# A change to a kernel

A Trainium2 kernel in Tile. Each change is traced through the code before it is run; then its result is given, and at the end why.

## The inputs

From the reference program:

~~~python
kernel_name = 'mk_adj_preln_d2_adj_64_8a1050'
~~~

The reference program's inputs, by name, type and shape:

~~~text
x: float32 [4096, 64]
adj: float32 [4096, 4096]
L0_gnn_weight: float32 [64, 64]
L0_gnn_bias: float32 [64]
L1_gnn_weight: float32 [64, 64]
L1_gnn_bias: float32 [64]
~~~

## The kernel

This version passes the check below. Parts that the changes do not touch are left out, as marked.

~~~python
import math
from contextlib import ExitStack
import numpy as np
import concourse.bass as bass
import concourse.tile as tile
from concourse import mybir
from concourse.masks import make_identity, make_lower_triangular
from concourse._compat import with_exitstack
F32 = mybir.dt.float32
BF16 = mybir.dt.bfloat16
F8 = mybir.dt.float8e4
AF = mybir.ActivationFunctionType
ALU = mybir.AluOpType
AX = mybir.AxisListType
PSUM = bass.MemoryType.PSUM
P = 128
LN_EPS = 1e-5
MIN_NORM = 1e-15
DEG_MIN = 1e-8
MAX_NEIGH = 100.0
CLIP2 = 2.0 * math.atanh(float(np.float32(1.0 - 1e-5)))
HALF_CLIP2 = float(np.float32(CLIP2 / 2.0))
CLIP2 = 2.0 * HALF_CLIP2
U_MIN = 2e-4
U_SLOPE = 2.0 * (2.0 / 3.0 - 8.0 / 15.0 * U_MIN)
Y_MIN = 2.0 ** -24
B_MIN = 1e-7
LN_SHIFT = 34
LN2 = math.log(2.0)
BIG = 128.0
W_SHIFT = 26
I32 = mybir.dt.int32
F8W = mybir.dt.float8e5
QB = 8
GRP = 16
CAND = 24
ELL = 8
EXTRA = 8
TAILW = CAND - ELL + EXTRA
SUB = 40
REST = 64
TB = 2
MAXT = 3
ROW1 = 4096.0
W8_SHIFT = 15
MAX_DEG = 30
TANH_LOW = 0.09
TANH_C = [-1 / 3, 2 / 15, -17 / 315, 62 / 2835, -1382 / 155925, 21844 / 6081075]
TANH_TOP = 20.0
# ... lines 50 to 60 left out
):
    nc = tc.nc
    N, D = x.shape
    NB = N // P
    SB = 4
    SW = SB * P
    NS = NB // SB
    DA = D + 2
    x_v = x.rearrange("(b p) c -> p b c", p=P)
    out_v = out.rearrange("(b p) c -> p b c", p=P)
    const = ctx.enter_context(tc.tile_pool(name="const", bufs=1))
    maskp = ctx.enter_context(tc.tile_pool(name="mask", bufs=1))
    vp = ctx.enter_context(tc.tile_pool(name="vp", bufs=1, space=bass.MemoryType.DRAM))
    nc.scalar.preload_act_table_set("natural_log_exp_and_others")
    ident = const.tile([P, P], F32, name="ident")
    make_identity(nc, ident)
    ones = const.tile([P, P], F32, name="ones")
    nc.vector.memset(ones, 1.0)
    shp_c = const.tile([P, 1], F32, name="shp_c")
    nc.vector.memset(shp_c, 0.5 * LN_SHIFT * LN2)
    shm_c = const.tile([P, 1], F32, name="shm_c")
    nc.vector.memset(shm_c, -0.5 * LN_SHIFT * LN2)
    low_c = const.tile([P, 1], F32, name="low_c")
    nc.vector.memset(low_c, U_SLOPE * U_MIN)
    one_deg = const.tile([P, D + 3], BF16, name="one_deg")
    nc.vector.memset(one_deg, 0.0)
    nc.vector.memset(one_deg[:, D + 2 : D + 3], 1.0)
    ident_b = const.tile([P, P], BF16, name="ident_b")
    nc.vector.tensor_copy(ident_b, ident)
    w0_sb = const.tile([D, D], F32, name="w0_sb")
    nc.scalar.dma_start(out=w0_sb, in_=w0)
    w1_sb = const.tile([D, D], F32, name="w1_sb")
    nc.scalar.dma_start(out=w1_sb, in_=w1)
    b0_sb = const.tile([P, D], F32, name="b0_sb")
    nc.scalar.dma_start(out=b0_sb, in_=b0.partition_broadcast(P))
    b1_sb = const.tile([P, D], F32, name="b1_sb")
    nc.scalar.dma_start(out=b1_sb, in_=b1.partition_broadcast(P))
    def cols(t, n=D):
        return t.unsqueeze(2).to_broadcast([t.shape[0], t.shape[1], n])
    def layernorm_relu(pool, xin, h, sq):
        mean = pool.tile([P, NB], F32, name="ln_mean")
        ve = pool.tile([P, NB], F32, name="ln_ve")
        r = pool.tile([P, NB], F32, name="ln_r")
        t = pool.tile([P, NB], F32, name="ln_t")
        nc.vector.tensor_reduce(mean, xin, AX.X, ALU.add)
        nc.vector.tensor_scalar(mean, mean, 1.0 / D, None, ALU.mult)
        nc.vector.tensor_tensor(h, xin, cols(mean), ALU.subtract)
        nc.scalar.activation(sq, h, AF.Square)
        nc.vector.tensor_reduce(ve, sq, AX.X, ALU.add)
# ... lines 110 to 115 left out
        nc.vector.tensor_tensor(r, r, t, ALU.mult)
        nc.vector.scalar_tensor_tensor(h, h, 0.0, cols(r), ALU.max, ALU.mult)
    masks = [maskp.tile([P, NB, SW], F8, name=f"mask{s}") for s in range(NS)]
    v_dram = vp.tile([N, D], F32, name="v_dram")
    with ExitStack() as l0:
        keep = l0.enter_context(tc.tile_pool(name="keep", bufs=1))
        hb = keep.tile([P, NB, DA + 1], F32, name="hb")
        lhs = keep.tile([DA, N], F32, name="lhs")
        bv = keep.tile([P, NB], F32, name="bv")
        ab = keep.tile([P, NB], F32, name="ab")
        rb = keep.tile([P, NB], F32, name="rb")
        sg = keep.tile([P, NB], F32, name="sg")
        nsg = keep.tile([P, NB], F32, name="nsg")
        kap = keep.tile([P, NB], F32, name="kap")
        with tc.tile_pool(name="prep", bufs=1) as prep, tc.tile_pool(
            name="prep_ps", bufs=2, space=PSUM
        ) as pps:
            xin = prep.tile([P, NB, D], F32, name="xin")
            nc.sync.dma_start(out=xin, in_=x_v)
            h = prep.tile([P, NB, D], F32, name="h")
            sq = prep.tile([P, NB, D], F32, name="sq")
            x2 = prep.tile([P, NB], F32, name="x2")
# ... lines 138 to 140 left out
            nc.vector.tensor_scalar(bv, x2, -1.0, 1.0, ALU.mult, ALU.add)
            nc.vector.tensor_scalar(ab, bv, -1.0, None, ALU.mult)
            nc.vector.scalar_tensor_tensor(ab, bv, B_MIN, ab, ALU.max, ALU.max)
            nc.vector.reciprocal(rb, ab)
            nc.vector.tensor_scalar(sg, bv, 0.0, 2.0, ALU.is_ge, ALU.mult)
            nc.vector.tensor_scalar(sg, sg, -1.0, None, ALU.add)
            nc.vector.tensor_scalar(nsg, sg, -HALF_CLIP2, None, ALU.mult)
            nc.vector.tensor_scalar(kap, bv, MIN_NORM, 0.5, ALU.max, ALU.mult)
            nc.vector.tensor_tensor(kap, kap, rb, ALU.mult)
            nc.vector.tensor_tensor(hb[:, :, 0:D], h, cols(rb), ALU.mult)
            nc.vector.tensor_tensor(hb[:, :, D : D + 1], x2.unsqueeze(2), rb.unsqueeze(2), ALU.mult)
            nc.vector.tensor_copy(hb[:, :, D + 1 : D + 2], rb.unsqueeze(2))
            nc.vector.memset(hb[:, :, DA : DA + 1], 0.0)
            for g in range(NS):
                tp = pps.tile([P, SW], F32, name="tp")
# ... lines 156 to 158 left out
        adjp = l0.enter_context(tc.tile_pool(name="adjp", bufs=4))
        work = l0.enter_context(tc.tile_pool(name="work", bufs=4))
        work3 = l0.enter_context(tc.tile_pool(name="work3", bufs=3))
        work2 = l0.enter_context(tc.tile_pool(name="work2", bufs=2))
        side = l0.enter_context(tc.tile_pool(name="side", bufs=2))
        fin = l0.enter_context(tc.tile_pool(name="fin", bufs=1))
        ps_u = l0.enter_context(tc.tile_pool(name="ps_u", bufs=2, space=PSUM))
        ps_a = l0.enter_context(tc.tile_pool(name="ps_a", bufs=2, space=PSUM))
        ps_g = l0.enter_context(tc.tile_pool(name="ps_g", bufs=2, space=PSUM))
        ps_m = l0.enter_context(tc.tile_pool(name="ps_m", bufs=2, space=PSUM))
        def group(s):
            hb2 = fin.tile([P, SB, DA], F32, name="hb2")
# ... lines 171 to 174 left out
            tp = ps_m.tile([P, SW], F32, name="mi")
            for k in range(SB):
                nc.tensor.transpose(tp[0:DA, bass.ts(k, P)], hb2[:, k, :], ident)
            rhs = side.tile([DA, SW], F32, name="rhs")
            nc.scalar.copy(rhs, tp[0:DA, :])
            sp = ps_m.tile([P, SW], F32, name="mi")
            for k in range(SB):
                dg = fin.tile([P, P], F32, name="dg")
# ... lines 183 to 185 left out
            sgb = side.tile([P, SW], BF16, name="sgb")
            nc.scalar.copy(sgb, sp)
            return {
                "rhs": rhs,
                "sgb": sgb,
                "g": ps_g.tile([P, SW], F32, name="g"),
            }
        def load(s, j):
            a_sb = adjp.tile([P, SB, P], F32, name="a_sb")
            nc.sync.dma_start(
                out=a_sb,
                in_=adj[bass.ts(s, SW), bass.ts(j, P)].rearrange("(b p) f -> p b f", p=P),
            )
            return a_sb
        def distance(t):
            j, gr = t["j"], t["gr"]
            u_ps = ps_u.tile([P, SW], F32, name="u_ps")
# ... lines 203 to 205 left out
            t["u"] = u = work.tile([P, SW], F32, name="u")
            t["q"] = q = work3.tile([P, SW], F32, name="q")
            t["d"] = d = work3.tile([P, SW], F32, name="d")
            t["r"] = r = work.tile([P, SW], F32, name="r")
# ... lines 210 to 216 left out
        def sum_roots(t):
            nc.gpsimd.tensor_tensor(t["u"], t["u"], t["q"], ALU.add)
        def arcsinh(t):
            nc.scalar.activation(t["u"], t["u"], AF.Ln, bias=1.0, scale=2.0)
        def clip(t):
            j, u, q = t["j"], t["u"], t["q"]
            nc.vector.tensor_scalar(
                q, t["gr"]["sgb"], nsg[:, j : j + 1], HALF_CLIP2, ALU.mult, ALU.add
            )
            nc.vector.scalar_tensor_tensor(u, u, CLIP2, q, ALU.min, ALU.max)
        def weigh_edges(t):
            nc.gpsimd.tensor_tensor(t["r"], t["u"], t["r"], ALU.mult)
            nc.gpsimd.tensor_tensor(t["r"], t["r"], t["d"], ALU.add)
        def transpose(t):
            a_ps = ps_a.tile([P, SW], BF16, name="a_ps")
            upper = t["a"].bitcast(BF16)
            for k in range(SB):
                nc.tensor.transpose(a_ps[:, bass.ts(k, P)], upper[:, k, 1 : 2 * P : 2], ident_b)
            nc.scalar.activation(masks[t["s"]][:, t["j"], :], a_ps, AF.Copy, saturate=False)
        def aggregate(t):
            s, j, r = t["s"], t["j"], t["r"]
            at = masks[s][:, j, :]
            g = t["gr"]["g"][0 : DA + 1, :]
            nc.tensor.matmul(g, lhsT=one_deg, rhs=at, start=(j == 0), stop=False)
            nc.vector.tensor_tensor(r, at, r, ALU.mult)
            nc.tensor.matmul(g, lhsT=hb[:, j, :], rhs=r, start=False, stop=(j == NB - 1))
        def finish(s, gr):
            bs = bass.ts(s, SB)
            gs = fin.tile([DA + 1, SW], F32, name="gs")
            nc.scalar.copy(gs, gr["g"][0 : DA + 1, :])
            gp = ps_m.tile([P, SW], F32, name="mi")
# ... lines 248 to 250 left out
            gc = fin.tile([P, SB, DA + 1], F32, name="gc")
            nc.vector.tensor_copy(gc, gpv)
            kd = fin.tile([P, SB], F32, name="kd")
            av = fin.tile([P, SB], F32, name="av")
            dt = fin.tile([P, SB], F32, name="dt")
            tmp = fin.tile([P, SB, D], F32, name="tmp")
# ... lines 257 to 259 left out
            nc.vector.reciprocal(kd, dt)
            nc.vector.tensor_tensor(kd, kd, kap[:, bs], ALU.mult)
            nc.vector.tensor_tensor(tmp, hb[:, bs, 0:D], gc[:, :, 0:D], ALU.mult)
            nc.vector.tensor_reduce(dt, tmp, AX.X, ALU.add)
            nc.vector.tensor_tensor(dt, dt, ab[:, bs], ALU.mult)
            nc.vector.tensor_tensor(
                av.unsqueeze(2), gc[:, :, D : D + 1], gc[:, :, D + 1 : D + 2], ALU.add
            )
            nc.vector.scalar_tensor_tensor(av, dt, -2.0, av, ALU.mult, ALU.add)
            nc.vector.tensor_tensor(av, av, ab[:, bs], ALU.mult)
            nc.vector.tensor_tensor(tmp, hb[:, bs, 0:D], cols(av), ALU.mult)
            agg = gc[:, :, 0:D]
            nc.vector.tensor_tensor(agg, agg, cols(bv[:, bs]), ALU.mult)
            nc.vector.tensor_tensor(tmp, agg, tmp, ALU.subtract)
            nc.vector.tensor_tensor(tmp, tmp, cols(kd), ALU.mult)
            tp = ps_m.tile([P, SW], F32, name="mi")
            for k in range(SB):
                nc.tensor.transpose(tp[0:D, bass.ts(k, P)], tmp[:, k, :], ident)
            at = fin.tile([DA + 1, SW], F32, name="gs")
            nc.scalar.copy(at[0:D, :], tp[0:D, :])
            tr = ps_m.tile([P, SW], F32, name="mi")
# ... lines 281 to 297 left out
        for n in range(len(tiles) + 3):
            if n < len(tiles):
                s, j = tiles[n]
                gr = group(s) if j == 0 else live[n - 1]["gr"]
                live[n] = {"s": s, "j": j, "gr": gr, "a": load(s, j)}
            with tc.manual_schedule():
# ... lines 304 to 320 left out
    l1 = ctx.enter_context(tc.tile_pool(name="l1", bufs=1))
    x1 = l1.tile([P, NB, D], F32, name="x1")
    sup = l1.tile([P, NB, 2 * D], BF16, name="sup")
    sup3 = l1.tile([P, NB, D], BF16, name="sup3")
    tri_f = l1.tile([P, P], F32, name="tri_f")
    make_lower_triangular(nc, tri_f, val=1.0, diag=False)
    nc.vector.scalar_tensor_tensor(tri_f, ident, -BIG, tri_f, ALU.mult, ALU.add)
    before = l1.tile([P, P], BF16, name="before")
    nc.vector.tensor_copy(before, tri_f)
    rest = l1.tile([P, P], BF16, name="rest")
    nc.vector.tensor_scalar(rest, tri_f, -1.0, 1.0, ALU.mult, ALU.add)
    w_c = l1.tile([P, 1], F32, name="w_c")
    nc.vector.memset(w_c, -(BIG + W_SHIFT) * LN2)
    pair = l1.tile([P, D], F32, name="pair")
    nc.vector.tensor_tensor(pair, ident[:, 0:D], ident[:, D : 2 * D], ALU.add)
    rows = l1.tile([P, NB], mybir.dt.int32, name="rows")
    nc.gpsimd.iota(rows, pattern=[[P, NB]], base=0, channel_multiplier=1)
    with tc.tile_pool(name="mid", bufs=1) as mid, tc.tile_pool(name="mid2", bufs=2) as mid2, tc.tile_pool(
        name="mid_ps", bufs=2, space=PSUM
    ) as mps:
        nc.sync.dma_start(out=x1, in_=x_v)
        h = mid.tile([P, NB, D], F32, name="h1")
        sq = mid.tile([P, NB, D], F32, name="sq1")
        vn = mid.tile([P, NB], F32, name="vn")
        th = mid.tile([P, NB], F32, name="th")
        v_all = mid.tile([P, NB, D], F32, name="v_all")
# ... lines 347 to 359 left out
        nc.vector.tensor_tensor(th, th, vn, ALU.mult)
        nc.vector.tensor_tensor(sq, v_all, cols(th), ALU.mult)
        nc.vector.tensor_tensor(x1, x1, sq, ALU.add)
        layernorm_relu(mid, x1, h, sq)
        for g in range(NS):
            bs = bass.ts(g, SB)
            tp = mps.tile([P, SW], F32, name="tp1")
            for k in range(SB):
                nc.tensor.transpose(tp[0:D, bass.ts(k, P)], h[:, g * SB + k, :], ident)
            ht = mid2.tile([D, SW], F32, name="ht")
            nc.scalar.copy(ht, tp[0:D, :])
            sp = mps.tile([P, SB, D], F32, name="sp1")
# ... lines 372 to 375 left out
            res = mid2.tile([P, SB, D], F32, name="res")
# ... lines 377 to 383 left out
    wk = ctx.enter_context(tc.tile_pool(name="wk", bufs=8))
    fk = ctx.enter_context(tc.tile_pool(name="fk", bufs=2))
    def write(s, o_ps, pool):
        bs = bass.ts(s, SB)
        ot = fk.tile([P, SW], F32, name="ot")
        nc.scalar.mul(ot, o_ps, 2.0**W_SHIFT)
        rp = pool.tile([P, SW], F32, name=f"t{s % 4}")
# ... lines 391 to 395 left out
        o_sb = fk.tile([P, SB, D], F32, name="o_sb")
        nc.vector.tensor_tensor(o_sb, rpv, x1[:, bs, :], ALU.add)
        nc.sync.dma_start(out=out_v[:, bs, :], in_=o_sb)
    for half in range(2):
        with tc.tile_pool(name=f"ps_t{half}", bufs=1, space=PSUM) as ps_t, tc.tile_pool(
            name=f"ps_o{half}", bufs=1, space=PSUM
        ) as ps_o:
            groups = range(half * 4, half * 4 + 4)
            t_ps = {s: ps_t.tile([P, SW], F32, name=f"t{s % 4}") for s in groups}
            o_ps = {s: ps_o.tile([P, SW], F32, name=f"o{s % 4}") for s in groups}
# ... lines 406 to 419 left out
            with tc.manual_schedule():
                prev = None
                for j in reversed(range(NB)):
# ... lines 423 to 434 left out
                    for s in groups:
                        ws[s] = wk.tile([P, SW], BF16, name="w")
# ... lines 437 to 462 left out
):
    nc = tc.nc
    N, D = x.shape
    NB = N // P
    NQ = NB // QB
    QR = QB * P
    DT = D + 1
    UC = 512
    NU = N // UC
    NG = N // GRP
    GB = P // GRP
    NSL = 2 * ELL + MAXT * TB
    SB = 4
    SW = SB * P
    x_v = x.rearrange("(b p) c -> p b c", p=P)
    out_v = out.rearrange("(b p) c -> p b c", p=P)
    dram = ctx.enter_context(tc.tile_pool(name="dram", bufs=1, space=bass.MemoryType.DRAM))
    tab_d = dram.tile([N, DT], F32, name="tab_d")
    hp_d = dram.tile([N, 3 * DT], BF16, name="hp_d")
    tl_d = [dram.tile([QB, P, TAILW], F32, name=f"tl_d{q}") for q in range(NQ)]
    ta_d = [dram.tile([P, SUB], F32, name=f"ta_d{q}") for q in range(NQ)]
    flag_d = dram.tile([1, 1], I32, name="flag_d")
    def by_rows(t):
        return t.rearrange("(b p) c -> p b c", p=P)
    with ExitStack() as fast:
        fast.enter_context(tc.block(name="lists", schedule_with_timeline_sim=True))
        const = fast.enter_context(tc.tile_pool(name="const", bufs=1))
        maskp = fast.enter_context(tc.tile_pool(name="mask", bufs=1))
        nc.scalar.preload_act_table_set("natural_log_exp_and_others")
        ident = const.tile([P, P], F32, name="ident")
        make_identity(nc, ident)
        ident_b = const.tile([P, P], BF16, name="ident_b")
        nc.vector.tensor_copy(ident_b, ident)
        shp_c = const.tile([P, 1], F32, name="shp_c")
        nc.vector.memset(shp_c, 0.5 * LN_SHIFT * LN2)
        shm_c = const.tile([P, 1], F32, name="shm_c")
        nc.vector.memset(shm_c, -0.5 * LN_SHIFT * LN2)
        w_c = const.tile([P, 1], F32, name="w_c")
        nc.vector.memset(w_c, (W8_SHIFT - BIG) * LN2)
        b0_sb = const.tile([P, D], F32, name="b0_sb")
        nc.scalar.dma_start(out=b0_sb, in_=b0.partition_broadcast(P))
        b1_sb = const.tile([P, D], F32, name="b1_sb")
        nc.scalar.dma_start(out=b1_sb, in_=b1.partition_broadcast(P))
        w0_sb = const.tile([D, D], F32, name="w0_sb")
        nc.scalar.dma_start(out=w0_sb, in_=w0)
        w1_sb = const.tile([D, D], F32, name="w1_sb")
        nc.scalar.dma_start(out=w1_sb, in_=w1)
        before = const.tile([P, P], BF16, name="before")
        rest = const.tile([P, P], BF16, name="rest_b")
        part_i = const.tile([P, 1], I32, name="part_i")
        nc.gpsimd.iota(part_i, pattern=[[0, 1]], base=0, channel_multiplier=1)
        grp_i = const.tile([P, 1], I32, name="grp_i")
        nc.vector.tensor_scalar(grp_i, part_i, 4, None, ALU.logical_shift_right)
        grp = const.tile([P, 1], F32, name="grp")
        nc.vector.tensor_copy(grp, grp_i)
        col8_i = const.tile([P, GB], I32, name="col8_i")
        nc.gpsimd.iota(col8_i, pattern=[[1, GB]], base=0, channel_multiplier=0)
        gm = const.tile([P, GB], F32, name="gm")
        nc.vector.tensor_scalar(gm, col8_i, grp, None, ALU.is_equal)
        pw_i = const.tile([P, 1], I32, name="pw_i")
# ... lines 523 to 525 left out
        pk = const.tile([P, GB], BF16, name="pk")
        nc.vector.tensor_scalar(pk, gm, pw_i.bitcast(F32), None, ALU.mult)
        gn = const.tile([1, 2 * NG], BF16, name="gn")
        ones_r = const.tile([1, P], BF16, name="ones_r")
        nc.vector.memset(ones_r, 1.0)
        ones_c = const.tile([P, 1], F32, name="ones_c")
        nc.vector.memset(ones_c, 1.0)
        row_b = const.tile([P, 1], F32, name="row_b")
        nc.vector.tensor_copy(row_b, part_i)
        nc.vector.tensor_scalar(row_b, row_b, ROW1, ROW1 - 1.0, ALU.mult, ALU.add)
        row128 = const.tile([P, P], F32, name="row128")
        full = const.tile([P, NQ, 6], F32, name="full")
        nc.vector.memset(full, 0.0)
        bv = const.tile([P, NB], F32, name="bv")
        kap = const.tile([P, NB], F32, name="kap")
        srb = const.tile([P, NB], F32, name="srb")
        deg = const.tile([P, NB], F32, name="deg")
        ell_v = const.tile([P, NB, ELL], F32, name="ell_v")
        ell_i = const.tile([P, NB, ELL], I32, name="ell_i")
        tail_i = const.tile([P, NB, TB], I32, name="tail_i")
        tail_r = const.tile([P, NB, TB], F32, name="tail_r")
        acc = const.tile([P, NB, D], F32, name="acc")
        nc.vector.memset(acc, 0.0)
        def cols(t, n=D):
            return t.unsqueeze(2).to_broadcast([t.shape[0], t.shape[1], n])
        def layernorm_relu(pool, xin, h, sq):
            nb = xin.shape[1]
            mean = pool.tile([P, nb], F32, name="ln_mean")
            ve = pool.tile([P, nb], F32, name="ln_ve")
            r = pool.tile([P, nb], F32, name="ln_r")
            t = pool.tile([P, nb], F32, name="ln_t")
            nc.vector.tensor_reduce(mean, xin, AX.X, ALU.add)
            nc.vector.tensor_scalar(mean, mean, 1.0 / D, None, ALU.mult)
            nc.vector.tensor_tensor(h, xin, cols(mean), ALU.subtract)
            nc.scalar.activation(sq, h, AF.Square)
            nc.vector.tensor_reduce(ve, sq, AX.X, ALU.add)
# ... lines 562 to 567 left out
            nc.vector.tensor_tensor(r, r, t, ALU.mult)
            nc.vector.scalar_tensor_tensor(h, h, 0.0, cols(r), ALU.max, ALU.mult)
        def tanh_over(pool, s):
            rn, n, th, p = (pool.tile(list(s.shape), F32, name=f"th_{k}") for k in "rntp")
# ... lines 572 to 594 left out
        masks = [maskp.tile([P, NB + 1, QR], F8, name=f"mask{q}") for q in range(NQ)]
        adjp = fast.enter_context(tc.tile_pool(name="adjp", bufs=4))
        lst = fast.enter_context(tc.tile_pool(name="lst", bufs=1))
        prep = fast.enter_context(tc.tile_pool(name="prep", bufs=1))
        late2 = masks[NQ - 2].bitcast(F32).rearrange("p b c -> p (b c)")[:, 16 * QR // 4 :]
        gn_i = late2[0:1, 0 : 2 * NG].bitcast(I32)
        nc.gpsimd.iota(gn_i, pattern=[[0, 2], [1, NG]], base=0, channel_multiplier=0)
        nc.vector.tensor_copy(gn, gn_i)
        row_i = late2[:, 2 * NG : 2 * NG + P].bitcast(I32)
        nc.gpsimd.iota(row_i, pattern=[[1, P]], base=1, channel_multiplier=0)
        nc.vector.tensor_copy(row128, row_i)
# ... lines 606 to 611 left out
        def part(at, n):
            return late[:, at : at + NB * n].rearrange("p (b c) -> p b c", c=n)
        xin = part(0, D)
        nc.sync.dma_start(out=xin, in_=x_v)
        tab = part(NB * D, DT)
        sq = part(NB * (D + DT), D)
        x2 = prep.tile([P, NB], F32, name="x2")
        ab = prep.tile([P, NB], F32, name="ab")
        sg = prep.tile([P, NB], F32, name="sg")
        h = tab[:, :, 1:DT]
        layernorm_relu(prep, xin, h, sq)
        nc.scalar.activation(sq, h, AF.Square)
        nc.vector.tensor_reduce(x2, sq, AX.X, ALU.add)
        nc.vector.tensor_scalar(bv, x2, -1.0, 1.0, ALU.mult, ALU.add)
        nc.vector.tensor_scalar(ab, bv, -1.0, None, ALU.mult)
        nc.vector.scalar_tensor_tensor(ab, bv, B_MIN, ab, ALU.max, ALU.max)
        nc.vector.reciprocal(ab, ab)
        nc.vector.tensor_scalar(kap, bv, MIN_NORM, 0.5, ALU.max, ALU.mult)
        nc.vector.tensor_tensor(kap, kap, ab, ALU.mult)
        nc.vector.tensor_scalar(sg, bv, 0.0, 2.0, ALU.is_ge, ALU.mult)
        nc.vector.scalar_tensor_tensor(srb, sg, -1.0, ab, ALU.add, ALU.mult)
        nc.vector.tensor_copy(tab[:, :, 0], srb)
        nc.sync.dma_start(out=by_rows(tab_d), in_=tab)
        hp = masks[NQ - 2].bitcast(BF16).rearrange("p b c -> p (b c)")[:, 0 : NB * 3 * DT]
        hp = hp.rearrange("p (b n c) -> p b n c", n=3, c=DT)
        for n in range(3):
            nc.vector.tensor_copy(hp[:, :, n, :], tab)
# ... lines 639 to 641 left out
        gp = fast.enter_context(tc.tile_pool(name="gp", bufs=2))
        blk = fast.enter_context(tc.tile_pool(name="blk", bufs=1))
        blk2 = fast.enter_context(tc.tile_pool(name="blk2", bufs=2))
        mid = fast.enter_context(tc.tile_pool(name="mid", bufs=1))
        ps_a = fast.enter_context(tc.tile_pool(name="ps_a", bufs=2, space=PSUM))
        ps_w = fast.enter_context(tc.tile_pool(name="ps_w", bufs=1, space=PSUM))
        ps_t = fast.enter_context(tc.tile_pool(name="ps_t", bufs=1, space=PSUM))
        ps_o = fast.enter_context(tc.tile_pool(name="ps_o", bufs=1, space=PSUM))
        ps_s = fast.enter_context(tc.tile_pool(name="ps_s", bufs=1, space=PSUM))
        ps_m = fast.enter_context(tc.tile_pool(name="ps_m", bufs=1, space=PSUM))
        EARLY = {"tail_rows":30,"differ":30,"weigh":30,"total":30,"total_tail":30,"ell_lists":30,"tail_split":20,"tail_first":20,"tail_second":20,"gather":30,"fetch":30}
        st = {}
        groups = [(0, 8), (8, 8), (16, 8), (24, 4), (28, 4)]
        def load(rb, n):
            a_ps = ps_a.tile([P, 2, SB, P], BF16, name="a_ps")
            for m in range(2):
                a_sb = adjp.tile([P, UC], F32, name="a_sb")
# ... lines 659 to 670 left out
        def pack(rb, n):
            q, b = divmod(rb, QB)
            if n == 0 and rb % 2 == 0:
                st["words"] = ps_w.tile([P, 2, NG], F32, name="words")
                nc.tensor.matmul(
                    st["words"].rearrange("p k g -> p (k g)"), lhsT=ones_r, rhs=gn,
                    start=True, stop=True,
                )
            words = st["words"]
            for j in range(2 * SB * n, 2 * SB * n + 2 * SB):
                nc.tensor.matmul(
# ... lines 682 to 688 left out
        def fetch_words(rb):
            st["wsb"] = lst.tile([P, 2, NG], F32, name="wsb")
            nc.scalar.copy(st["wsb"], st["words"])
        def search(rb):
            q, b = divmod(rb, QB)
            if b == 0:
                st["cand", q] = lst.tile([P, QB, CAND], F32, name="cand")
            src = st["wsb"][:, rb % 2, :]
            for r in range(CAND // 8):
                top = st["cand", q][:, b, r * 8 : r * 8 + 8]
                nc.vector.max(out=top, in_=src)
                if r < CAND // 8 - 1:
                    nc.vector.match_replace(
                        out=src, in_to_replace=top, in_values=src, imm_value=0.0
                    )
        def ell_lists(rb):
            q, b = divmod(rb, QB)
            w = st["cand", q][:, b : b + 2, 0:ELL]
            r2 = slice(rb, rb + 2)
            ci = lst.tile([P, 2, ELL], I32, name="ci2")
            e = lst.tile([P, 2, ELL], I32, name="e2")
            kk = lst.tile([P, 2, ELL], F32, name="kk2")
            t = lst.tile([P, 2, ELL], F32, name="t2")
            nc.vector.tensor_copy(ci, w)
            nc.vector.tensor_scalar(
                ci, ci, NG - 1, 4, ALU.bitwise_and, ALU.logical_shift_left
            )
            nc.vector.tensor_scalar(e, w.bitcast(I32), 23, None, ALU.logical_shift_right)
            nc.vector.tensor_scalar(kk, e, -134.0, None, ALU.add)
            nc.vector.tensor_tensor(t, kk, ci, ALU.add)
            nc.vector.scalar_tensor_tensor(ell_v[:, r2], kk, 0.0, t, ALU.is_gt, ALU.mult)
            nc.vector.tensor_scalar(ell_i[:, r2], ell_v[:, r2], -1.0, 0.0, ALU.add, ALU.max)
        def tail_split(q):
            cand = st["cand", q]
            fl = full[:, q, :]
            bs = bass.ts(q, QB)
            nc.vector.tensor_reduce(fl[:, 0:1], cand[:, :, CAND - 1], AX.X, ALU.max)
            nc.vector.tensor_scalar(fl[:, 0:1], fl[:, 0:1], 1.0 / NG, None, ALU.mult)
            NC = QB * CAND
            scr = mid.tile([P, 6 * NC], F32, name="scr")
            gf, e, p = (scr[:, n * NC : (n + 1) * NC].bitcast(I32) for n in range(3))
            v3 = scr[:, 3 * NC :].rearrange("p (a n b) -> p a n b", a=QB, n=3)
            w = cand.rearrange("p a b -> p (a b)")
            nc.vector.tensor_copy(gf, w)
            nc.vector.tensor_scalar(
                gf, gf, NG - 1, 4, ALU.bitwise_and, ALU.logical_shift_left
            )
            kk = e.bitcast(F32)
            t = p.bitcast(F32)
            for n in range(3):
                wi = w.bitcast(I32)
                nc.vector.tensor_scalar(p, wi, 0x7F800000, None, ALU.bitwise_and)
                nc.vector.tensor_scalar(e, wi, 23, None, ALU.logical_shift_right)
                nc.vector.tensor_tensor(w, w, p.bitcast(F32), ALU.subtract)
                nc.vector.tensor_scalar(kk, e, -134.0, None, ALU.add)
                nc.vector.tensor_tensor(t, kk, gf, ALU.add)
                nc.vector.scalar_tensor_tensor(
                    v3[:, :, n, :],
                    kk.rearrange("p (a b) -> p a b", a=QB),
                    0.0,
                    t.rearrange("p (a b) -> p a b", a=QB),
# ... lines 750 to 754 left out
            ex = lst.tile([P, QB, EXTRA], F32, name="ex")
# ... lines 756 to 760 left out
            tl = lst.tile([P, QB, TAILW], F32, name="tl")
            NL = CAND - ELL
            first = v3[:, :, 0, ELL:CAND]
            for dst, v in ((tl[:, :, 0:NL], first), (tl[:, :, NL:TAILW], ex)):
                nc.vector.tensor_scalar(dst, v, row_b, None, ALU.add)
# ... lines 766 to 772 left out
        def tail_first(q):
            ti = lst.tile([P, 8 * TAILW], F32, name="ti")
# ... lines 775 to 777 left out
            ta = lst.tile([P, SUB], F32, name="ta")
# ... lines 779 to 786 left out
            tac = lst.tile([P, 4, SUB // 4], F32, name="tac")
            nc.vector.tensor_copy(tac, ta.rearrange("p (m k) -> p k m", k=4))
            nc.sync.dma_start(out=ta_d[q], in_=tac.rearrange("p k m -> p (k m)"))
        def tail_second(q):
            M = SUB // 4
            GW = P // 8
            tb_i = lst.tile([4 * QB, GW * M], F32, name="tb_i")
# ... lines 794 to 799 left out
            tb = lst.tile([4 * QB, REST], F32, name="tb")
# ... lines 801 to 808 left out
            lt = lst.tile([32, REST], F32, name="lt")
            nc.vector.transpose(lt, tb)
            lv = lt.rearrange("p (s t n b) -> p s n b t", s=2, t=TB, n=2)
            li = lst.tile([P, QB, TB], I32, name="li")
# ... lines 813 to 820 left out
        def fetch(u):
            rb = u["ell"]
            u["hi"] = hi = blk2.tile([P, 2, D], F32, name="hi")
            nc.scalar.dma_start(out=hi, in_=by_rows(tab_d)[:, rb : rb + 2, 1:DT])
            if u["tail"]:
                t0, nt = u["tail"]
                u["hr"] = hr = blk2.tile([P, MAXT, 3 * DT], BF16, name="hr")
                nc.scalar.dma_start(out=hr[:, 0:nt, :], in_=by_rows(hp_d)[:, t0 : t0 + nt, :])
        def gather(u):
            rb = u["ell"]
            g = u["g"] = gp.tile([P, NSL, DT], F32, name="g")
            idx = [ell_i[:, rb + b, s : s + 1] for b in range(2) for s in range(ELL)]
            if u["tail"]:
                t0, nt = u["tail"]
                idx += [tail_i[:, t0 + b, t : t + 1] for b in range(nt) for t in range(TB)]
            for k, i in enumerate(idx):
# ... lines 837 to 841 left out
                )
            u["ns"] = len(idx)
        def tail_rows(u):
            if not u["tail"]:
                return
            t0, nt = u["tail"]
            nb = nt * TB
            oh = u["oh"] = blk.tile([P, MAXT * TB, P], BF16, name="oh")
            row = tail_r[:, t0 : t0 + nt].rearrange("p b t -> p (b t)")
            nc.vector.tensor_tensor(
                oh[:, 0:nb],
                row128.unsqueeze(1).to_broadcast([P, nb, P]),
                cols(row, P),
                ALU.is_equal,
            )
            mp = ps_m.tile([P, MAXT * TB, P], BF16, name="mi")
            for k in range(nb):
                nc.tensor.transpose(mp[:, k, :], oh[:, k, :], ident_b)
            mt = blk.tile([P, MAXT * TB, P], BF16, name="mt")
            nc.scalar.copy(mt[:, 0:nb], mp[:, 0:nb])
            sel = u["sel"] = ps_s.tile([P, MAXT * TB, DT], F32, name="sel")
            for k in range(nb):
                for n in range(3):
                    nc.tensor.matmul(
                        sel[:, k, :],
                        lhsT=mt[:, k, :],
                        rhs=u["hr"][:, k // TB, n * DT : n * DT + DT],
                        start=(n == 0),
                        stop=(n == 2),
                    )
        E2 = 2 * ELL
        def differ(u):
            g, rb, ns = u["g"], u["ell"], u["ns"]
            d = u["d"] = blk.tile([P, NSL, DT], F32, name="d")
            nc.vector.tensor_tensor(
                d[:, 0:E2, 0:D].rearrange("p (b s) c -> p b s c", b=2),
                g[:, 0:E2, 1:DT].rearrange("p (b s) c -> p b s c", b=2),
                u["hi"].unsqueeze(2).to_broadcast([P, 2, ELL, D]),
                ALU.subtract,
            )
            w = u["w"] = blk.tile([P, NSL], F32, name="w")
            nc.vector.tensor_tensor(
                w[:, 0:E2].rearrange("p (b s) -> p b s", b=2),
                g[:, 0:E2, 0].rearrange("p (b s) -> p b s", b=2),
                srb[:, rb : rb + 2].unsqueeze(2).to_broadcast([P, 2, ELL]),
                ALU.mult,
            )
            if ns > E2:
                sel = u["sel"][:, 0 : ns - E2]
                nc.vector.tensor_tensor(
                    d[:, E2:ns, 0:D], g[:, E2:ns, 1:DT], sel[:, :, 1:DT], ALU.subtract
                )
                nc.vector.tensor_tensor(w[:, E2:ns], g[:, E2:ns, 0], sel[:, :, 0], ALU.mult)
            rj = u["rj"] = blk.tile([P, NSL], F32, name="rj")
            gj = g[:, 0:ns, 0]
            nc.vector.scalar_tensor_tensor(rj[:, 0:ns], gj, -1.0, gj, ALU.mult, ALU.max)
            nc.scalar.activation(g[:, 0:ns, 1:DT], d[:, 0:ns, 0:D], AF.Square)
        def weigh(u, stage):
            d, ns = u["d"], u["ns"]
            if stage == 0:
                for n in ("u", "q_", "r", "dd", "s2"):
                    u[n] = blk.tile([P, NSL], F32, name=n)
            w, rj, uu, qq, r, dd, s2 = (
                u[n][:, 0:ns] for n in ("w", "rj", "u", "q_", "r", "dd", "s2")
            )
            if stage == 0:
                d2 = d[:, 0:ns, D]
                nc.vector.tensor_reduce(d2, u["g"][:, 0:ns, 1:DT], AX.X, ALU.add)
                nc.vector.tensor_tensor(w, w, d2, ALU.mult)
                nc.vector.scalar_tensor_tensor(uu, w, -1.0, w, ALU.mult, ALU.max)
                nc.vector.tensor_scalar(dd, uu, U_MIN, -U_SLOPE, ALU.min, ALU.mult)
                nc.vector.tensor_scalar(uu, uu, U_MIN, None, ALU.max)
                nc.vector.tensor_scalar(s2, w, 0.0, 2.0, ALU.is_ge, ALU.mult)
                nc.vector.scalar_tensor_tensor(qq, s2, -1.0, uu, ALU.add, ALU.add)
                nc.vector.scalar_tensor_tensor(qq, qq, Y_MIN, uu, ALU.max, ALU.mult)
                nc.scalar.activation(qq, qq, AF.Ln, scale=2.0 ** -LN_SHIFT)
                nc.scalar.activation(r, qq, AF.Exp, bias=shm_c, scale=-0.5)
                nc.scalar.activation(qq, qq, AF.Exp, bias=shp_c, scale=0.5)
                nc.vector.tensor_scalar(s2, s2, -HALF_CLIP2, CLIP2, ALU.mult, ALU.add)
            elif stage == 1:
                nc.vector.tensor_tensor(uu, uu, qq, ALU.add)
                nc.scalar.activation(uu, uu, AF.Ln, bias=1.0, scale=2.0)
            else:
                nc.vector.scalar_tensor_tensor(uu, uu, CLIP2, s2, ALU.min, ALU.max)
                nc.vector.tensor_tensor(r, uu, r, ALU.mult)
                nc.vector.scalar_tensor_tensor(r, dd, U_SLOPE * U_MIN, r, ALU.add, ALU.add)
                nc.vector.tensor_tensor(r, r, rj, ALU.mult)
        def total(u):
            d, rb, ns, r, s = u["d"], u["ell"], u["ns"], u["r"], u["g"]
            q, b = divmod(rb, QB)
            if b == 0:
                st["y", q] = blk2.tile([P, QB, DT], F32, name="y")
            if ns > E2:
                t0, nt = u["tail"]
                mr = blk.tile([P, MAXT * TB, P], F32, name="mr")
                nc.vector.tensor_tensor(
                    mr[:, 0 : nt * TB], u["oh"][:, 0 : nt * TB], cols(r[:, E2:ns], P), ALU.mult
                )
                ag = u["ag"] = ps_s.tile([P, MAXT * TB, DT], F32, name="sel")
                for k in range(nt * TB):
                    nc.tensor.matmul(
                        ag[:, k // TB, :], lhsT=mr[:, k, :], rhs=d[:, E2 + k, :],
                        start=(k % TB == 0), stop=(k % TB == TB - 1),
                    )
            re = r[:, 0:E2]
            nc.vector.scalar_tensor_tensor(
                re, ell_v[:, rb : rb + 2].rearrange("p b s -> p (b s)"), 0.0, re,
                ALU.is_gt, ALU.mult,
            )
            nc.vector.tensor_tensor(s[:, 0:E2], d[:, 0:E2], cols(re, DT), ALU.mult)
            sv = s[:, 0:E2].rearrange("p (b s) c -> p b s c", b=2)
            for n in (4, 2, 1):
                dst = sv[:, :, 0:n] if n > 1 else st["y", q][:, b : b + 2, :].unsqueeze(2)
                nc.vector.tensor_tensor(dst, sv[:, :, 0:n], sv[:, :, n : 2 * n], ALU.add)
        def total_tail(u):
            if u["tail"]:
                t0, nt = u["tail"]
                q, b = divmod(t0, QB)
                y = st["y", q][:, b : b + nt, :]
                nc.vector.tensor_tensor(y, y, u["ag"][:, 0:nt], ALU.add)
        def product(m, src, w_sb, dst):
            for g in range(src.shape[1] // SB):
                pool, name = (ps_a, "a_ps") if m else (ps_o, "o")
                tp = pool.tile([P, SW], F32, name=name)
                for k in range(SB):
                    nc.tensor.transpose(tp[0:D, bass.ts(k, P)], src[:, g * SB + k, :], ident)
                ht = mid.tile([D, SW], F32, name="ht")
                nc.scalar.copy(ht, tp[0:D, :])
                sp = pool.tile([P, SB, D], F32, name=name)
# ... lines 971 to 975 left out
        def middle(m, stage):
            b0, nb = groups[m]
            bs = slice(b0, b0 + nb)
            y = st["y", b0 // QB][:, b0 % QB : b0 % QB + nb, :]
            v = y[:, :, 0:D]
            if stage == 0:
                scr = mid.tile([P, 6 * QB * CAND], F32, name="scr")
                hq, xq = (
                    scr[:, n * nb * D : (n + 1) * nb * D].rearrange("p (b c) -> p b c", b=nb)
                    for n in range(2)
                )
                st["hq"], st["xq"] = hq, xq
                nc.sync.dma_start(out=hq, in_=by_rows(tab_d)[:, bs, 1:DT])
                nc.sync.dma_start(out=xq, in_=x_v[:, bs, :])
                kd = mid.tile([P, QB], F32, name="kd")[:, 0:nb]
                ka = mid.tile([P, QB], F32, name="ka")[:, 0:nb]
                nc.vector.tensor_scalar(kd, deg[:, bs], DEG_MIN, None, ALU.max)
                nc.vector.reciprocal(kd, kd)
                nc.vector.tensor_tensor(kd, kd, kap[:, bs], ALU.mult)
                nc.vector.tensor_tensor(ka, kd, bv[:, bs], ALU.mult)
                nc.vector.tensor_tensor(kd, kd, y[:, :, D], ALU.mult)
                nc.vector.tensor_tensor(v, v, cols(ka), ALU.mult)
                nc.vector.tensor_tensor(hq, hq, cols(kd), ALU.mult)
                nc.vector.tensor_tensor(v, v, hq, ALU.subtract)
            elif stage == 1:
                hq = st["hq"]
                def add_b0(g, sp):
                    nc.vector.tensor_tensor(
                        hq[:, bass.ts(g, SB), :],
                        sp,
                        b0_sb.unsqueeze(1).to_broadcast([P, SB, D]),
                        ALU.add,
                    )
                product(m, v, w0_sb, add_b0)
            elif stage == 2:
                hq, xq = st["hq"], st["xq"]
                vn = mid.tile([P, QB], F32, name="vn")[:, 0:nb]
                nc.scalar.activation(v, hq, AF.Square)
                nc.vector.tensor_reduce(vn, v, AX.X, ALU.add)
                th = tanh_over(mid, vn)
                nc.vector.tensor_tensor(hq, hq, cols(th), ALU.mult)
                nc.vector.tensor_tensor(xq, xq, hq, ALU.add)
                layernorm_relu(mid, xq, hq, v)
            else:
                hq, xq = st["hq"], st["xq"]
                sup = st["sup", m] = blk2.tile([P, QB, 3 * D], BF16, name="sup")
                def split(g, sp):
                    gs = bass.ts(g, SB)
                    res = v[:, gs, :]
                    nc.vector.tensor_copy(res, sp)
                    for n in range(3):
                        part = sup[:, gs, n * D : n * D + D]
                        nc.vector.tensor_copy(part, res)
                        if n < 2:
                            nc.vector.tensor_tensor(res, res, part, ALU.subtract)
                product(m, hq, w1_sb, split)
                nc.vector.tensor_tensor(
                    xq, xq, b1_sb.unsqueeze(1).to_broadcast([P, nb, D]), ALU.add
                )
                nc.vector.tensor_tensor(acc[:, bs, :], acc[:, bs, :], xq, ALU.add)
        def ranks(p, j):
            if j == NB - 1:
                st["t", p] = ps_t.tile([P, 2, SW], F32, name="t")
            t = st["t", p]
            if j < NB - 1:
                for n in range(2):
# ... lines 1042 to 1058 left out
        def collect(m, p, n):
            b0, nb = groups[m]
            pool, name = (ps_a, "a_ps") if m and n % 2 else (ps_o, "o")
            o = pool.tile([P, 2, 3 * D], F32, name=name)
            for k in range(2):
                for j in range(nb):
                    nc.tensor.matmul(
                        o[:, k, :],
                        lhsT=masks[p].bitcast(F8W)[:, b0 + j + 1, bass.ts(2 * n + k, P)],
                        rhs=st["sup", m][:, j, :],
                        start=(j == 0),
                        stop=(j == nb - 1),
                    )
            red = blk2.tile([P, 2, D], F32, name="red")
# ... lines 1073 to 1077 left out
                a, red.rearrange("p k c -> p (k c)"), 2.0**-W8_SHIFT, a, ALU.mult, ALU.add
            )
        def write(p, n):
            b = p * QB + n * SB
            nc.sync.dma_start(out=out_v[:, b : b + SB, :], in_=acc[:, b : b + SB, :])
        plan = []
        def at(when, fn, *args):
            plan.append((when, len(plan), fn, args))
        T0, TL = 6.0, 10.0
        def loaded(rb):
            return T0 + TL * (rb + 1)
        for rb in range(NB):
            for n in range(NU // 2):
                t = T0 + TL * (rb + n / 4)
                at(t, load, rb, n)
                at(t + TL / 4 * 1.3, pack, rb, n)
            if rb % 2:
                at(loaded(rb) + 1.0, fetch_words, rb)
                at(loaded(rb) + 2.0, search, rb - 1)
                at(loaded(rb) + 4.2, search, rb)
                at(loaded(rb) + 5.0, ell_lists, rb - 1)
        for q in range(NQ):
            t = loaded(q * QB + QB - 1) + 6.0
            at(t, tail_split, q)
            at(t + 12.0, tail_first, q)
            at(t + 20.0, tail_second, q)
        tails = {4: (0, 3), 5: (3, 3), 6: (6, 2)}
        for q in range(1, NQ):
            for n, (b, m) in enumerate(((0, 3), (3, 3), (6, 2))):
                tails[4 + 3 * q + n] = (q * QB + b, m)
        units = [{"ell": 2 * n, "tail": tails.get(n)} for n in range(NB // 2)]
        t = 46.0
        u_fetch = 0.0
        SH = 6.0
        ready, todo = {}, []
        for n, u in enumerate(units):
            start = max(t, loaded(u["ell"] + 1) + 6.0)
            took = 1.26 * (E2 + (u["tail"][1] * TB if u["tail"] else 0))
            t = start + took
            at(u_fetch, fetch, u)
            at(start, gather, u)
            z = start + SH
            u_fetch = z + 3.0
            at(z, tail_rows, u)
            at(z + 1.0, differ, u)
# ... lines 1123 to 1129 left out
            todo = []
            for m, (g0, nb) in enumerate(groups):
                if u["tail"] and m not in ready and g0 + nb <= sum(u["tail"]):
                    todo += [(m, z0) for z0 in (1.5, 4.5, 5.5, 7.5)]
                    ready[m] = t + 30.0
        for k, (m, z0) in enumerate(todo):
            at(z + 9.0 + z0, middle, m, k % 4)
        made = {}
        t = loaded(QB - 1) + 4.0
        for p in range(NQ):
            t = max(t, loaded(p * QB + QB - 1) + 4.0)
            for j in reversed(range(NB)):
                at(t, ranks, p, j)
# ... lines 1143 to 1163 left out
        fm = mid.tile([P, 1], F32, name="fm")
        nc.vector.tensor_reduce(fm, full, AX.XY, ALU.max)
        nc.vector.tensor_scalar(fm, fm, 1.0, None, ALU.is_ge)
        fp = ps_m.tile([P, 1], F32, name="mi")
        nc.tensor.matmul(fp[0:1, :], lhsT=fm, rhs=ones_c, start=True, stop=True)
        fi = mid.tile([1, 1], I32, name="fi")
# ... lines 1170 to 1174 left out
_INS = ["x", "adj", "L0_gnn_weight", "L0_gnn_bias", "L1_gnn_weight", "L1_gnn_bias"]
def kernel(**inputs):
# ... lines 1177 to 1180 left out
    for name in _INS:
        a = np.ascontiguousarray(inputs[name])
        arrays[f"in_{name}"] = a
        args.append(
            nc.dram_tensor(f"in_{name}", a.shape, mybir.dt.from_np(a.dtype), kind="ExternalInput").ap()
        )
    args.append(nc.dram_tensor("out_0", (4096, 64), F32, kind="ExternalOutput").ap())
# ... lines 1188 to 1192 left out
~~~

## The check

Each version is built for the chip and then run in the instruction-level simulator with its race detector on. The run must end, and the outputs must be finite and agree with the reference within bounds. A version can fail by a data race, a semaphore race, a deadlock, NaN or inf, wrong values, a read of memory that it has not written, or a refusal by the build. The simulator fills memory that was never written with NaN and refuses most reads of bytes that still belong to an earlier tile. Tile gives a tile its slot at its first write; tiles of one tag take their slots in the order in which the code first writes them, while other ready work may be reordered; a deadlock over slots is found when the kernel is built.

## Change 1, to the kernel above

~~~diff
--- before.py
+++ after.py
@@ -627,7 +627,6 @@
         nc.vector.scalar_tensor_tensor(ab, bv, B_MIN, ab, ALU.max, ALU.max)
         nc.vector.reciprocal(ab, ab)
         nc.vector.tensor_scalar(kap, bv, MIN_NORM, 0.5, ALU.max, ALU.mult)
-        nc.vector.tensor_tensor(kap, kap, ab, ALU.mult)
         nc.vector.tensor_scalar(sg, bv, 0.0, 2.0, ALU.is_ge, ALU.mult)
         nc.vector.scalar_tensor_tensor(srb, sg, -1.0, ab, ALU.add, ALU.mult)
         nc.vector.tensor_copy(tab[:, :, 0], srb)
@@ -701,14 +700,14 @@
                     nc.vector.match_replace(
                         out=src, in_to_replace=top, in_values=src, imm_value=0.0
                     )
-        def ell_lists(rb):
+        def ell_lists(rb, nb):
             q, b = divmod(rb, QB)
-            w = st["cand", q][:, b : b + 2, 0:ELL]
-            r2 = slice(rb, rb + 2)
-            ci = lst.tile([P, 2, ELL], I32, name="ci2")
-            e = lst.tile([P, 2, ELL], I32, name="e2")
-            kk = lst.tile([P, 2, ELL], F32, name="kk2")
-            t = lst.tile([P, 2, ELL], F32, name="t2")
+            w = st["cand", q][:, b : b + nb, 0:ELL]
+            r2 = slice(rb, rb + nb)
+            ci = lst.tile([P, 4, ELL], I32, name="ci4")[:, 0:nb]
+            e = lst.tile([P, 4, ELL], I32, name="e4")[:, 0:nb]
+            kk = lst.tile([P, 4, ELL], F32, name="kk4")[:, 0:nb]
+            t = lst.tile([P, 4, ELL], F32, name="t4")[:, 0:nb]
             nc.vector.tensor_copy(ci, w)
             nc.vector.tensor_scalar(
                 ci, ci, NG - 1, 4, ALU.bitwise_and, ALU.logical_shift_left
@@ -893,8 +892,8 @@
                 )
                 nc.vector.tensor_tensor(w[:, E2:ns], g[:, E2:ns, 0], sel[:, :, 0], ALU.mult)
             rj = u["rj"] = blk.tile([P, NSL], F32, name="rj")
-            gj = g[:, 0:ns, 0]
-            nc.vector.scalar_tensor_tensor(rj[:, 0:ns], gj, -1.0, gj, ALU.mult, ALU.max)
+            wn = w[:, 0:ns]
+            nc.vector.scalar_tensor_tensor(rj[:, 0:ns], wn, -1.0, wn, ALU.mult, ALU.max)
             nc.scalar.activation(g[:, 0:ns, 1:DT], d[:, 0:ns, 0:D], AF.Square)
         def weigh(u, stage):
             d, ns = u["d"], u["ns"]
@@ -907,8 +906,7 @@
             if stage == 0:
                 d2 = d[:, 0:ns, D]
                 nc.vector.tensor_reduce(d2, u["g"][:, 0:ns, 1:DT], AX.X, ALU.add)
-                nc.vector.tensor_tensor(w, w, d2, ALU.mult)
-                nc.vector.scalar_tensor_tensor(uu, w, -1.0, w, ALU.mult, ALU.max)
+                nc.vector.tensor_tensor(uu, rj, d2, ALU.mult)
                 nc.vector.tensor_scalar(dd, uu, U_MIN, -U_SLOPE, ALU.min, ALU.mult)
                 nc.vector.tensor_scalar(uu, uu, U_MIN, None, ALU.max)
                 nc.vector.tensor_scalar(s2, w, 0.0, 2.0, ALU.is_ge, ALU.mult)
@@ -927,7 +925,7 @@
                 nc.vector.scalar_tensor_tensor(r, dd, U_SLOPE * U_MIN, r, ALU.add, ALU.add)
                 nc.vector.tensor_tensor(r, r, rj, ALU.mult)
         def total(u):
-            d, rb, ns, r, s = u["d"], u["ell"], u["ns"], u["r"], u["g"]
+            d, rb, ns, r = (u[k] for k in ("d", "ell", "ns", "r"))
             q, b = divmod(rb, QB)
             if b == 0:
                 st["y", q] = blk2.tile([P, QB, DT], F32, name="y")
@@ -948,8 +946,8 @@
                 re, ell_v[:, rb : rb + 2].rearrange("p b s -> p (b s)"), 0.0, re,
                 ALU.is_gt, ALU.mult,
             )
-            nc.vector.tensor_tensor(s[:, 0:E2], d[:, 0:E2], cols(re, DT), ALU.mult)
-            sv = s[:, 0:E2].rearrange("p (b s) c -> p b s c", b=2)
+            nc.vector.tensor_tensor(d[:, 0:E2], d[:, 0:E2], cols(re, DT), ALU.mult)
+            sv = d[:, 0:E2].rearrange("p (b s) c -> p b s c", b=2)
             for n in (4, 2, 1):
                 dst = sv[:, :, 0:n] if n > 1 else st["y", q][:, b : b + 2, :].unsqueeze(2)
                 nc.vector.tensor_tensor(dst, sv[:, :, 0:n], sv[:, :, n : 2 * n], ALU.add)
@@ -1083,19 +1081,21 @@
         plan = []
         def at(when, fn, *args):
             plan.append((when, len(plan), fn, args))
-        T0, TL = 6.0, 10.0
+        T0, TL, TLOAD = 6.0, 10.0, 8.0
         def loaded(rb):
             return T0 + TL * (rb + 1)
         for rb in range(NB):
             for n in range(NU // 2):
-                t = T0 + TL * (rb + n / 4)
+                t = T0 + TLOAD * (rb + n / 4)
                 at(t, load, rb, n)
-                at(t + TL / 4 * 1.3, pack, rb, n)
+                at(t + TLOAD / 4 * 1.3, pack, rb, n)
             if rb % 2:
                 at(loaded(rb) + 1.0, fetch_words, rb)
                 at(loaded(rb) + 2.0, search, rb - 1)
                 at(loaded(rb) + 4.2, search, rb)
-                at(loaded(rb) + 5.0, ell_lists, rb - 1)
+                nl = 2 if rb < 4 else 4
+                if (rb + 1) % nl == 0:
+                    at(loaded(rb) + 5.0, ell_lists, rb + 1 - nl, nl)
         for q in range(NQ):
             t = loaded(q * QB + QB - 1) + 6.0
             at(t, tail_split, q)
~~~

### Trace

1. The diff in order.
 - Prep: drops `nc.vector.tensor_tensor(kap, kap, ab, ALU.mult)`, so `kap` (const) loses the factor 1/|bv|.
 - `ell_lists(rb, nb)`: handles `nb` blocks; the `lst` tags become `ci4`, `e4`, `kk4`, `t4` of [P, 4, ELL], sliced to `nb`.
 - `differ`: `rj` is now |w| instead of |g[..., 0]|.
 - `weigh` stage 0: `uu` = `rj * d2`; `w` keeps its value.
 - `total`: the products and the tree sum go in place into `d` instead of `g`.
 - Plan: `TLOAD` = 8.0 paces `load` and `pack`, while `loaded()` keeps `TL` = 10.0. From rb = 4 on, `ell_lists` is planned once per four blocks.

2. Does dropping the factor from `kap` change the result? `ab` holds 1/|bv| after the `reciprocal`, and `srb` is that with a sign. For ELL slots `w` is `g[..., 0] * srb[rb]`; for tail slots it is `g[..., 0] * sel[:, :, 0]`, with `sel` selecting the row's table entry. So |w| = 1/|b_i| · 1/|b_j|, and `r * rj` gains 1/|b_i|. In `middle`, `v` is scaled by `ka` (from `kap`), and `hq` by `kd * y[:, :, D]`; both are linear in `y`. The removed factor returns exactly once through `y`. The algebra agrees.

3. Does the sign test survive? `s2` tested `w * d2`; now it tests `w`. d2 is a sum of squares, so signs agree except at d2 = 0 with w < 0. That needs equal rows with opposite signs of `bv`, which is not consistent as equal rows have equal `bv`. For an empty tail entry with a zero one-hot row, `sel` is 0, so `w` and `rj` are 0 and `uu` becomes `U_MIN`: finite.

4. Is `rj` read before it is written? `differ` writes `w[:, 0:E2]`, and `w[:, E2:ns]` if ns > E2, then `rj[:, 0:ns]`, all on the vector engine with semaphores from Tile. `weigh` reads it later. All three operands are F32 in SBUF from partition 0. Closed.

5. Does the in-place sum in `total` harm the tail matmuls? They read `d[:, E2 + k, :]`, slots 16 and up. The new write covers slots 0 to 15, so the bytes are disjoint. Each tree step writes 0:n from the same 0:n plus n:2n, so output and first input coincide exactly. The Square read of `d` on the scalar engine precedes in trace order, and Tile orders the later write after it. Column D of `d` was filled by the `tensor_reduce`. Closed.

6. Does the `ell_lists` body stay in bounds? rb = 1 gives (0, 2), rb = 3 gives (2, 2), rb = 5 fails (5 + 1) % 4, rb = 7 gives (4, 4), rb = 11 gives (8, 4), rb = 31 gives (28, 4). For (4, 4), q = 0, b = 4, and `cand` is sliced 4:8 of 8. Every block 0 to 31 is covered once. Tile growth is 4 · 64 = 256 bytes per partition.

7. When does each call fall in the plan? The entries are `(when, len(plan), fn, args)`, with a tie-breaker. The lines that replay the plan are left out. In append order all `search` calls would precede all `tail_split` calls. Replay by `when` is what the times serve. `EARLY` gives 30 to both `ell_lists` and `gather`, so it does not swap that pair.

8. Does `fetch_words` still see its own words? NU = 8, so n runs 0 to 3. `pack(2, 0)` is now at 6 + 16 + 2.6 = 24.6; earlier it was 6 + 20 + 3.25 = 29.25. `fetch_words(1)` is at loaded(1) + 1 = 27. So `pack(2, 0)`, with rb % 2 == 0, replaces `st["words"]` by a new tile before `fetch_words(1)` copies `st["words"]`. `pack(2, 1)` at 26.6 is also before it. The copy takes the started words of rows 2 and 3, not those of rows 0 and 1. Middle trip: `fetch_words(15)` is at 167, and `pack(20, 0)` at 168.6, so the dictionary then holds the tile begun at rb = 18. Last trip: packs end near 262, and `fetch_words(31)` at 327 reads the right pair. All earlier pairs get another pair's words: finite, but wrong lists. The first matmul over gn fills the whole tile, so this read itself is of written bytes.

9. Does each `gather` still follow its `ell_lists`? Units start at `max(t, loaded(ell + 1) + 6)`, t = 46, and each without a tail takes 1.26 · 16 = 20.16.
 - Unit 0 (ell 0): max(46, 32) = 46; its list is at loaded(1) + 5 = 31. Good.
 - Unit 1 (ell 2): max(66.16, 52) = 66.16; its list is at loaded(3) + 5 = 51. Good.
 - Unit 2 (ell 4): max(86.32, 72) = 86.32; its list is now the call (4, 4) at loaded(7) + 5 = 91. The earlier call for rows 4 and 5 stood at 71.
 So `gather` of unit 2 is traced 4.68 before the only writer of `ell_i[:, 4:8]`.

10. Could anything else have filled those index bytes? `ell_i` is a const tile of one slot with no memset, and only `ell_lists` is printed writing it. At that point rows 0 to 3 are written. The indices `ell_i[:, 4 + b, s : s + 1]` for b in 0, 1 are bytes never written. Tile derives dependencies from trace order, so the later write at 91 is ordered after this read, not before. The hidden lines of `gather` hold the indirect DMA call, but `idx` is built from these slices in printed code.

11. Other units: unit 3 (ell 6) starts at 106.48, after 91. Unit 4 (ell 8) starts at about 126.64, after loaded(11) + 5 = 131? No: 126.64 is before 131, though loaded(9) + 6 = 112 sets no later start. The same gap therefore meets rows 8 and 9.

12. Ranking. The stale `words` of step 8 give finite wrong lists that would show only in an output comparison. The index read of step 9 takes unwritten bytes during the run, and those bytes are then used as gather row numbers. It is fixed by trace order, not by timing, and it is met during the run, before the output comparison. The forecast is a read of memory never written, with wrong values as the second choice.

Verdict before the run: it reads memory that it has not written, or goes out of bounds (chance of passing: 4 in 100).

### Result

The version read memory that it had not written, or went out of bounds.

~~~text
RuntimeError: Attempt to read data for sbuf tensor ell_i_131 (id: 35) accessed memory that's uninitialized
~~~

## Trying a fix

Step 9 found this fault: `ell_i_131` (id 35) is `ell_i`, read for unit 2 at 86.32 before the list call at 91. Step 11's unit 4 and step 8's `words` share its root: `loaded()` still uses `TL`. It has to follow `TLOAD`, the pace of `load` and `pack`.

~~~diff
--- before.py
+++ after.py
@@ -1084,5 +1084,5 @@
         T0, TL, TLOAD = 6.0, 10.0, 8.0
         def loaded(rb):
-            return T0 + TL * (rb + 1)
+            return T0 + TLOAD * (rb + 1)
         for rb in range(NB):
             for n in range(NU // 2):
~~~

The lists for rows 4 to 7 and 8 to 11 move to 75 and 107, before the gathers at 86.32 and 126.64. `fetch_words(1)` moves to 23, after `pack(1, 3)` at 22.6 and before `pack(2, 0)` at 24.6; the 0.4 margin repeats for every pair. `tail_split` at 76, 140, 204 and 268 likely still misses the `middle` stages sharing `scr`. The left-out placement of `collect` and the new order over single PSUM slots remain the risk. Chance of passing: 83 in 100.

The patched version passed the check.

The pass bears out that pacing `loaded()` by `TLOAD` cures the fault, under the simulator; it was not run on a chip. Pacing, batching and algebra stay. The try names `loaded()` as the one root, which holds for step 8 but not for the index read. With 10.0 as the pace on both sides, the batched call for rows 4 to 7 would still stand at 91, after the gather at 86.32, so the batching alone makes that fault. The patch cures it by moving the call to 75 while the gather stays at 86.32. The message names no unit, so unit 2 is an inference, and the remark on `scr` guesses at left-out lines. The start bound still names only its own pair: 60 for unit 2, against a list at 75. Only the running `t` keeps that gather later.

## Why change 1 failed

The rule comes from the code's plan order and from the checker's refusal of unwritten bytes: a batched list has to be traced before the first gather that takes indices from it. Before the change each call served the pair of one unit, at loaded(5) + 5.0 = 71 for rows 4 and 5, one unit of time before that unit's earliest start.

Step 8's fault has its own rule: a dictionary name has to be read before the plan replaces it.

A chip would be harmed: the traced order puts the index read before the write, so the gather would use leftover bytes as row numbers. Not run.

The trace in hindsight. One detail is false: step 5 says that each tree step writes 0:n in place, but the last one, n = 1, writes `st["y", q]`; its conclusion stands. Step 9 decided it, and its times recount, as does step 11. Step 7 rested on the left-out replay lines, inferring order by `when`; the result agrees with that.

The second fault, in step 8, recounts too: `pack(2, 0)` at 24.6 before `fetch_words(1)` at 27. The message does not test it. The patched version lacks it: `fetch_words(1)` falls at 23. The algebra of steps 2 and 3 and the in-place sum of step 5 stay in the patched version, which agreed with the reference.

To carry over. When a change batches a producer over more blocks or gives one side of a hand-timed plan a new pace, recompute for each consumer whether its planned time still follows the batch's call, and whether a name in a shared dictionary is replaced before its reader.
